# A change to a kernel

A Trainium2 kernel in raw Bass. Each change is traced through the code before it is run; then its result is given, and at the end why.

## The inputs

From the reference program:

~~~python
kernel_name = 'mk_seq_preln_d1_jaxref_r8_7ce3b1'
~~~

The reference program's inputs, by name, type and shape:

~~~text
L0_attn_x: float32 [4, 1024, 128]
L0_attn_Wqkv: float32 [128, 384]
L0_attn_Wout: float32 [128, 128]
L0_ffn_group_centroids: float32 [8, 128]
L0_ffn_expert_centroids: float32 [32, 128]
L0_ffn_bias: float32 [32]
L0_ffn_wg: float32 [32, 128, 256]
L0_ffn_wu: float32 [32, 128, 256]
L0_ffn_wd: float32 [32, 256, 128]
L0_ffn_sg: float32 [128, 256]
L0_ffn_su: float32 [128, 256]
L0_ffn_sd: float32 [256, 128]
~~~

## The kernel

This version passes the check below. Parts that the changes do not touch are left out, as marked.

~~~python
from collections import namedtuple
from contextlib import ExitStack
import concourse.bass as bass
from concourse import mybir
F32 = mybir.dt.float32
F32R = mybir.dt.float32r
BF16 = mybir.dt.bfloat16
U32 = mybir.dt.uint32
ALU = mybir.AluOpType
ACT = mybir.ActivationFunctionType
AX = mybir.AxisListType
P = 128
H, DH, WIN = 16, 8, 64
# ... lines 14 to 19 left out
PEN_ROW = 7 * DH
NU = H // 4
NEG = -1e30
NE, NGR, TOPG, TOPK = 32, 8, 4, 4
EPG = NE // NGR
FF = 256
# ... lines 26 to 29 left out
def constants(N, T):
    import numpy as np
    cap = max(1, int(N / NE * TOPK * 1.25))
    p = np.arange(P)
    theta = (1.0 / np.float32(10000.0) ** (np.arange(HALF, dtype=np.float32) / np.float32(HALF))).astype(np.float32)
    pos = (np.arange(N) % T).astype(np.float32)
    freq = (pos[:, None] * theta[None, :]).astype(np.float32)
    per_tile = lambda a: a.reshape(N // P, P, HALF).transpose(1, 0, 2).reshape(P, -1)
    pen = np.zeros((P, N // P), np.float32)
    pen[PEN_ROW::STRIP, ::T // P] = NEG
    kb = np.arange(P)[None, :]
    qb = np.arange(WIN)[:, None]
    comb = np.zeros((P, P), np.float32)
    comb[:WIN] = np.where((kb > qb) & (kb <= qb + WIN), 0.0, NEG)
    head_rows = np.zeros((P, H), np.float32)
    for part in range(3):
        head_rows[WIN + part * H:WIN + (part + 1) * H] = np.eye(H)
    fields = {
# ... lines 48 to 50 left out
        "ident": np.eye(P),
        "before": (p[:, None] < p[None, :]),
        "maskq": np.where((kb > p[:, None] % WIN) & (kb <= p[:, None] % WIN + WIN), 0.0, NEG),
        "comb": comb,
        "head_rows": head_rows,
        "eye2": np.concatenate([np.eye(P)[:, :WIN], np.eye(P)[:, :WIN]], 1),
        "numbers": np.tile(np.arange(NE), (P, 1)),
        "pair": ((np.arange(N // P)[None, :, None] * P + p[:, None, None]) * TOPK + np.arange(TOPK)).reshape(P, -1),
# ... lines 59 to 64 left out
def block_kernel(nc, x, w_qkv, w_out, group_c, expert_c, bias, w_g, w_u, w_d, s_g, s_u, s_d, const, out, where, cap):
    BT, T, D = x.shape
    N = BT * T
    NT = N // P
    NSLOT = NE * cap
    ST = cap // P
    SPAN = P + WIN
    ROW = D + 1
# ... lines 73 to 79 stand in the diff
    slots_d = nc.dram_tensor("expert_slots", [NSLOT, ROW], F32, kind="Internal").ap()
    pairs_d = nc.dram_tensor("pair_results", [N * TOPK, D], F32, kind="Internal").ap()
    slots_v = slots_d.rearrange("(e p j) c -> e p (j c)", p=P, j=ST)
    pairs_v = pairs_d.rearrange("(t p k) d -> t p (k d)", p=P, k=TOPK)
    with ExitStack() as ctx:
        def sb(name, shape, dt=F32):
            return ctx.enter_context(nc.sbuf_tensor(name, shape, dt))
        def sem(name):
            return ctx.enter_context(nc.semaphore(name))
        bank = [ctx.enter_context(nc.psum_tensor(f"bank{i}", [P, 512], F32)) for i in range(8)]
        x_all = sb("x_all", [P, NT, D])
        xfT_all = sb("xfT_all", [P, N])
        gates = sb("gates", [P, NT, TOPK])
        cst = sb("cst", [P, const.shape[1]])
        def field(name):
            at, n = where[name]
            return cst[:, at:at + n]
        cos = field("cos").rearrange("p (t i) -> p t i", i=HALF)
        sin = field("sin").rearrange("p (t i) -> p t i", i=HALF)
        pen = field("pen")
        ident = field("ident")
        numbers = field("numbers")
        pair = field("pair").rearrange("p (t k) -> p t k", k=TOPK)
        wqkv = sb("wqkv", [P, 3 * D])
        wout = sb("wout", [P, D])
        ident_b = sb("ident_b", [P, P], BF16)
        before_b = sb("before_b", [P, P], BF16)
        ones_b = sb("ones_b", [P, P], BF16)
        maskq_b = sb("maskq_b", [P, P], BF16)
        comb_st = sb("comb_st", [P, H, P], BF16)
        comb_mv = sb("comb_mv", [P, 2, P], BF16)
        cent = sb("cent", [NGR + NE, D])
        cent_sq = sb("cent_sq", [NGR + NE, D])
        cent_n = sb("cent_n", [NGR + NE, 4])
        centT = sb("centT", [P, NGR + NE])
# ... lines 115 to 123 left out
        xn = sb("xn", [P, 2, D])
        xnT = sb("xnT", [P, 2, P])
        ra = sb("ra", [P, 2 * D])
        rb = sb("rb", [P, 2 * D])
        rr = sb("rr", [P, 2, 2 * D])
        r1 = sb("r1", [P, 2 * D])
        qk = sb("qk", [P, 2, 2, H, 8, DH], BF16)
        qT = sb("qT", [P, 2, NG, P], BF16)
        kT = sb("kT", [P, 2, NG, SPAN], BF16)
        v_cur = sb("v_cur", [P, 2, H, 32])
        v_mix = sb("v_mix", [P, 2, H, 32])
        mx = sb("mx", [P, 2, H])
        nm = sb("nm", [P, H])
        mp = sb("mp", [P, 2, 3, H], BF16)
        pt = sb("pt", [P, 2, NU, 512])
        pvT = sb("pvT", [P, 2, 512])
        rec = sb("rec", [P, H])
        on = sb("on", [P, 2, D])
        oT = sb("oT", [P, 2, P])
        xfe = sb("xfe", [P, 2, TOPK, ROW])
        xfT = sb("xfT", [P, 2, P])
        sc = sb("sc", [P, NGR + NE])
# ... lines 146 to 149 left out
        geq = sb("geq", [P, NGR, TOPG])
        gsel = sb("gsel", [P, NGR])
        gpen = sb("gpen", [P, NGR])
        em8 = sb("em8", [P, 8])
        ei8 = sb("ei8", [P, 8], U32)
        ed4 = sb("ed4", [P, 2, TOPK])
        ex4 = sb("ex4", [P, 2, TOPK])
        exs = sb("exs", [P, 2, 1])
        exr = sb("exr", [P, 1])
        oh = sb("oh", [P, TOPK, NE])
        msel = sb("msel", [P, 2, NE], BF16)
        macc = sb("macc", [P, 2, NE], BF16)
        ohp = sb("ohp", [P, TOPK, NE])
        posk = sb("posk", [P, TOPK])
        keep = sb("keep", [P, TOPK])
        slotf = sb("slotf", [P, TOPK])
        slotf2 = sb("slotf2", [P, TOPK])
        sidx = sb("sidx", [P, 2, TOPK], U32)
        sgw = sb("sgw", [P, FF])
        suw = sb("suw", [P, FF])
        sdw = sb("sdw", [P, 2, D])
        wgu = sb("wgu", [P, 2, 2, FF])
        wdn = sb("wdn", [P, 2, 2, D])
        sact = sb("sact", [P, 2, 2, 512])
        fill = sb("fill", [P, ST, ROW])
        xg = sb("xg", [P, 2, ST, ROW])
        wgu_parts = sb("wgu_parts", [P, 2, 2, 2, FF], F32R)
        xgT_parts = sb("xgT_parts", [P, 2, 2, cap], F32R)
        hact = sb("hact", [P, 2, 2, cap])
# ... lines 179 to 187 stand in the diff
        xfT_done xfT_evac xfT_kept router_done sc_ready route gate_exp gate_done sel_ready acc_ready pos_done
        pos_read slots slot_ready sh_gu sh_act sh_mul sh_down sh_added
        xgT_done xgT_hi xgT_lo wgu_hi wgu_lo gu_done h_act h_mul down_done y_evac ypair_ready yidx_ready comb_step stored""".split()
        S = namedtuple("Semaphores", names)(*[sem(n) for n in names])
        dispatched = [sem(f"dispatched{b}") for b in range(2)]
        wgu_arrived = [sem(f"wgu_arrived{b}") for b in range(2)]
# ... lines 194 to 200 stand in the diff
        def hold(eng):
            eng.nop(nofuse=True)
        def attention_steps(eng, step):
            FIRST = 6
            LAST = FIRST + (NT - 1 - FIRST) // 2 * 2
            def straight(tau):
                step(tau, *[tile_of((tau - k) // 2, (tau - k) % 2) if 0 <= tau - k < NT else None
                            for k in range(-1, 5)])
            for tau in range(-1, FIRST):
                straight(tau)
            with eng.Fori(0, (LAST - FIRST) // 2) as i:
# ... lines 212 to 214 left out
            for tau in range(LAST, NT + 4):
                straight(tau)
        def lagged_steps(eng, step, count, ahead):
# ... lines 218 to 224 left out
            with eng.Fori(0, (LAST - FIRST) // 2) as i:
# ... lines 226 to 229 left out
        def shared_steps(step, start, end):
            for m in range(start, end + 1):
                step(tile_of(m // 2, m % 2) if m < end else None,
                     tile_of((m - 1) // 2, (m - 1) % 2) if m > start else None)
        block = ctx.enter_context(nc.Block())
        @block.sync
# ... lines 236 to 241 stand in the diff
            def load_wdn(e, c):
                sp.dma_start(wdn[:, c], w_d[e].rearrange("(h p) n -> p h n", p=P)).then_inc(wdn_arrived[c], 16)
            def load_slots(e, c):
                sp.dma_start(xg[:, c].rearrange("p j c -> p (j c)"), slots_v[e]).then_inc(xg_arrived[c], 16)
            sp.wait_ge(S.fill_done, 2)
            with sp.Fori(0, NE) as e:
                sp.dma_start(slots_v[e], fill[:, :, :].rearrange("p j c -> p (j c)")).then_inc(S.filled, 16)
            sp.wait_ge(S.zero_done, 1)
            with sp.Fori(0, NT) as t:
                sp.dma_start(pairs_v[t], rload[:, 0].rearrange("p k d -> p (k d)")).then_inc(S.zeroed, 16)
# ... lines 252 to 254 left out
            for b in range(2):
                sp.wait_ge(dispatched[b], 16 * TOPK * (NT // 2))
            for e in range(2):
                load_slots(e, e)
            def reload(e, c):
                sp.wait_ge(S.xgT_done, 2 * (e - 1))
                sp.wait_ge(S.ypair_ready, e - 1)
                load_slots(e, c)
                sp.wait_ge(S.wgu_lo, e - 1)
                load_wgu(e, c)
            def reload_down(e, c):
                sp.wait_ge(S.down_done, e - 1)
                load_wdn(e, c)
            reload(2, 0)
            with sp.Fori(0, (NE - 4) // 2) as i:
# ... lines 270 to 272 left out
            reload(NE - 1, 1)
            reload_down(NE - 2, 0)
            reload_down(NE - 1, 1)
# ... lines 276 to 292 stand in the diff
            pool.wait_ge(S.cent_sum, 1)
            pool.wait_ge(S.cent_len, 1)
            g.tensor_scalar(cent_n[:, 1:2], cent_n[:, 0:1], 1e-24, None, ALU.max).then_inc(S.cent_len, 1)
            pool.wait_ge(S.cent_len, 2)
            g.tensor_tensor(cent_n[:, 2:3], cent_n[:, 1:2], mhalf[0:NGR + NE, 0:1], ALU.pow).then_inc(S.cent_len, 1)
            def step(tau, tn, tf, tp, ts, tw, tr):
                if tf is not None:
# ... lines 300 to 303 left out
                    g.tensor_tensor(rr[:, b], ra[:, :], rb[:, :], ALU.add).then_inc(S.rope_r, 1)
                if tr is not None:
                    pool.wait_ge(S.xfT_evac, tr.n + 1)
                    hold(pool)
                    g.tensor_copy(xfT_all[:, bass.ts(tr.n, P)], xfT[:, tr.b]).then_inc(S.xfT_kept, 1)
                if tw is not None or tn is not None:
# ... lines 310 to 315 left out
                    if isinstance(tau, int) and tau == -1:
                        pool.wait_ge(S.cent_len, 1)
                    g.tensor_tensor(pout[:, c, lo:hi], pin[:, c, lo:hi], mhalf[:, lo:hi], ALU.pow)\
                     .then_inc(S.pow_done, 1)
                if tf is not None:
                    pool.wait_ge(S.split_mid, 2 * tf.n + 2)
                    r = r1[:, :].rearrange("p (w h d) -> p w h d", w=2, h=H)
                    g.tensor_tensor(qk[:, tf.b, 0, :, 2, :], r[:, 0], qk[:, tf.b, 0, :, 4, :], ALU.subtract)\
                     .then_inc(S.split_lo, 1)
                    g.tensor_tensor(qk[:, tf.b, 1, :, 6, :], r[:, 1], qk[:, tf.b, 1, :, 4, :], ALU.subtract)\
                     .then_inc(S.split_lo, 1)
                if tw is not None:
                    wait(pool, dispatched[tw.b], 16 * TOPK * tw.half)
                    hold(pool)
                    g.tensor_copy(xfe[:, tw.b, :, D:ROW], pair[:, bass.ds(tw.n, 1), :].rearrange("p o k -> p k o"))\
                     .then_inc(S.xfe_id, 1)
                if tr is not None:
                    if isinstance(tr.n, int) and tr.n == 0:
                        pool.wait_ge(S.filled, 16 * NE)
# ... lines 335 to 339 left out
                    for k in range(TOPK):
                        g.indirect_dma_start(
                            out=slots_d, out_offset=bass.IndirectOffsetOnAxis(ap=sidx[:, tr.b, k:k + 1], axis=0),
# ... lines 343 to 345 left out
            pool.wait_ge(S.zeroed, 16 * NT)
            with pool.Fori(0, NE // 2) as i:
                for c in range(2):
# ... lines 349 to 352 left out
                    for j in range(ST):
                        g.indirect_dma_start(
                            out=pairs_d, out_offset=bass.IndirectOffsetOnAxis(ap=yidx[:, c, j:j + 1], axis=0),
                            in_=yout[:, c, j, :], in_offset=None, bounds_check=N * TOPK - 1,
                            oob_is_err=False).then_inc(y_sent[c], 16)
        @block.scalar
        def _(act):
            a = nc.scalar
            act.dma_start(cent[0:NGR, :], group_c).then_inc(S.cent_loaded, 16)
            act.dma_start(cent[NGR:NGR + NE, :], expert_c).then_inc(S.cent_loaded, 16)
            act.dma_start(wqkv[:, :], w_qkv).then_inc(S.attn_w_loaded, 16)
# ... lines 364 to 375 stand in the diff
                    wait(act, S.router_done, tr.n - 1)
                    wait(act, S.xfT_kept, tr.n - 1)
                    a.copy(xfT[:, tr.b], bank[4][:, 3 * D:3 * D + P]).then_inc(S.xfT_evac, 1)
                if tf is not None:
                    act.wait_ge(S.xnT_done, tf.n + 1)
                    wait(act, S.qkv_done, tf.n - 1)
                    a.copy(xnT[:, tf.b], bank[3][:, 2 * P:3 * P]).then_inc(S.xnT_evac, 1)
                if tp is not None:
# ... lines 384 to 386 left out
                    a.copy(kT[:, tp.b, :, WIN:SPAN], bank[6][:, :].bitcast(BF16).rearrange("p (g t) -> p g t", g=NG))\
                     .then_inc(S.kT_evac, 1)
                if tr is not None:
                    act.wait_ge(S.xf_ready, tr.n + 1)
                    a.copy(xfe[:, tr.b, 1:TOPK, 0:D], xfe[:, tr.b, 0:1, 0:D].broadcast_to([P, TOPK - 1, D]))\
                     .then_inc(S.xf_copied, 1)
                if tw is not None:
                    act.wait_ge(S.oT_done, tw.n + 1)
                    wait(act, S.wout_done, tw.n - 1)
                    a.copy(oT[:, tw.b], bank[3][:, 0:P]).then_inc(S.oT_evac, 1)
# ... lines 397 to 402 stand in the diff
                               rr[:, tf.b, w * D:(w + 1) * D].rearrange("p (h d) -> p h d", h=H)
                               .unsqueeze(2).broadcast_to([P, H, 3, DH])).then_inc(S.split_hi, 1)
                def exponentials(u):
# ... lines 406 to 420 left out
                if ts is not None:
                    act.wait_ge(S.pv_done, ts.n + 1)
                    wait(act, S.pvT_done, ts.n - 1)
                    a.copy(pvT[:, ts.b], bank[7][:, :]).then_inc(S.pv_evac, 1)
                if tp is not None:
                    act.wait_ge(S.mT_done, tp.n + 1)
                    wait(act, S.p2_scores, NU * (tp.n - 1))
                    a.copy(comb_mv[WIN:WIN + 3 * H, tp.b, :], bank[1][:, :].bitcast(BF16)[0:3 * H, 0:P])\
                     .then_inc(S.mT_evac, 1)
                if tf is not None:
                    b = tf.b
                    v = bank[4][:, 2 * D:3 * D].rearrange("p (h d) -> p h d", h=H)
# ... lines 433 to 435 left out
                    a.copy(v_cur[:, b, :, 0:DH], v).then_inc(S.v_evac, 1)
                    a.copy(v_mix[WIN:P, b, :, 0:DH], v[0:WIN]).then_inc(S.v_evac, 1)
                    if not isinstance(tf.n, int) or tf.n:
                        act.wait_ge(S.v_evac, 2 * tf.n)
                        a.copy(v_mix[0:WIN, b, :, 0:DH], v_cur[WIN:P, 1 - b, :, 0:DH]).then_inc(S.v_prev, 1)
                    wait(act, S.p2_scores, NU * (tf.n - 1))
                    act.wait_ge(S.qkT_done, 2 * tf.n + 1)
                    a.copy(qT[:, b], bank[5][:, :].bitcast(BF16).rearrange("p (g t) -> p g t", g=NG))\
                     .then_inc(S.qT_evac, 1)
            attention_steps(act, step)
            def shared_step(m, _):
                if m is not None:
                    for h in range(2):
                        act.wait_ge(S.sh_gu, 4 * m.n + (2 * h + 1))
                        wait(act, S.sh_down, m.n - 1)
                        a.activation(sact[:, m.b, h], bank[h][:, :], ACT.Silu).then_inc(S.sh_act, 1)
            shared_steps(shared_step, 0, SHARED_EARLY)
            def expert_step(en, e, ed):
# ... lines 454 to 458 left out
                if en is not None:
                    act.wait_ge(wgu_arrived[en.b], 32 * (en.half + 1))
                    wait(act, S.gu_done, 8 * (en.n - 1))
                    a.copy(wgu_parts[:, en.b, 0], wgu[:, en.b]).then_inc(S.wgu_hi, 1)
# ... lines 463 to 465 left out
                if ed is not None:
                    act.wait_ge(S.down_done, ed.n + 1)
                    wait(act, y_sent[ed.b], 16 * ST * ed.half)
                    a.copy(yout[:, ed.b, 0:4], bank[6][:, :].rearrange("p (j d) -> p j d", d=D))\
                     .then_inc(S.y_evac, 1)
                    a.copy(yout[:, ed.b, 4:ST], bank[7][:, 0:D].rearrange("p (j d) -> p j d", d=D))\
# ... lines 472 to 475 left out
            shared_steps(shared_step, SHARED_EARLY, N // 512)
            with act.Fori(0, NT // 2) as i:
                act.wait_ge(S.comb_step, 2 * TOPK * (i + 1))
                act.dma_start(out_v[:, bass.ds(2 * i, 2), :], x_all[:, bass.ds(2 * i, 2), :]).then_inc(S.stored, 16)
            act.wait_ge(S.stored, 16 * NT // 2)
# ... lines 481 to 492 stand in the diff
                    bk = bank[u % 2]
                    wait(pe, S.p1_reduced, NU * tp.n + (u - 1) if not isinstance(tp.n, int) or tp.n else u - 1)
                    if u == 1:
                        wait(pe, S.mT_evac, tp.n)
                    mm(bk[:, :].rearrange("p (c j) -> p c j", c=4), ident_b[:, :],
                       maskq_b[:, :].unsqueeze(1).broadcast_to([P, 4, P]), start=True, stop=False,
                       skip_group_check=True)
                    rows = slice(STRIP * s, STRIP * (s + 1))
                    for hb in range(2):
                        for c in range(4):
                            last = mm(bk[hb * WIN:(hb + 1) * WIN, c * P:(c + 1) * P],
                                      qT[rows, tp.b, g4 + c, hb * WIN:(hb + 1) * WIN],
                                      kT[rows, tp.b, g4 + c, hb * WIN:hb * WIN + P], start=False, stop=(c == 3),
                                      skip_group_check=True)
                    last.then_inc(S.p1_scores, 1)
                def second_scores(u):
                    s, g4 = u % NS, u // NS * 4
                    bk = bank[2 + u % 2]
                    wait(pe, S.exp_done, NU * ts.n + (u - 1) if not isinstance(ts.n, int) or ts.n else u - 1)
                    for c in range(4):
                        mm(bk[:, c * P:(c + 1) * P], comb_st[0:WIN + 3 * H, NS * (g4 + c) + s, :],
                           comb_mv[0:WIN + 3 * H, ts.b, :], start=(c == 0), stop=False, skip_group_check=True)
                    rows = slice(STRIP * s, STRIP * (s + 1))
                    for c in range(4):
                        for hb in range(2):
                            at = c * P + hb * WIN
                            last = mm(bk[:, at:at + WIN], kT[rows, ts.b, g4 + c, hb * WIN:hb * WIN + P],
                                      qT[rows, ts.b, g4 + c, hb * WIN:(hb + 1) * WIN], start=False,
                                      stop=(c == 3 and hb == 1), skip_group_check=True)
                    last.then_inc(S.p2_scores, 1)
                def weighted_values(u):
                    pe.wait_ge(S.exp_done, NU * ts.n + (u + 1))
                    for c in range(4):
                        h = NS * (u // NS * 4 + c) + u % NS
                        for hb in range(2):
                            vals = (v_cur if hb else v_mix)[:, ts.b, h, :]
                            at = c * P + hb * WIN
                            to = h // 4 * P + hb * WIN
                            last = mm(bank[7][32 * (h % 4):32 * (h % 4 + 1), to:to + WIN], vals,
                                      pt[:, ts.b, u, at:at + WIN], start=True, stop=True)
                    return last
                def transposed_parts(t, w):
# ... lines 535 to 537 left out
                    for gg in range(NG):
                        last = nc.tensor.transpose(
                            bank[5 + w][:, :].bitcast(BF16)[:, gg * P:(gg + 1) * P],
                            qk[:, t.b, w, NS * gg:NS * (gg + 1)].rearrange("p h c d -> p (h c d)"),
                            ident_b[:, :])
                    last.then_inc(S.qkT_done, 1)
                if tr is not None:
                    pe.wait_ge(S.xf_ready, tr.n + 1)
                    pe.wait_ge(S.v_evac, min(2 * (tr.n + 4), 2 * NT) if isinstance(tr.n, int) else 2 * (tr.n + 4))
                    nc.tensor.transpose(bank[4][:, 3 * D:3 * D + P], xfe[:, tr.b, 0, 0:D], ident[:, :])\
                      .then_inc(S.xfT_done, 1)
                if tf is not None:
                    pe.wait_ge(S.xn_ready, tf.n + 1)
                    wait(pe, S.exp_done, NU * (tf.n - 2))
                    nc.tensor.transpose(bank[3][:, 2 * P:3 * P], xn[:, tf.b], ident[:, :]).then_inc(S.xnT_done, 1)
# ... lines 553 to 555 left out
                if tr is not None:
                    pe.wait_ge(S.xfT_evac, tr.n + 1)
                    pe.wait_ge(S.pv_evac, min(tr.n + 2, NT) if isinstance(tr.n, int) else tr.n + 2)
                    mm(bank[7][:, 0:NGR + NE], xfT[:, tr.b], centT[:, :], start=True, stop=True)\
                      .then_inc(S.router_done, 1)
                if tf is not None:
                    pe.wait_ge(S.xnT_evac, tf.n + 1)
                    wait(pe, S.v_evac, 2 * tf.n)
# ... lines 564 to 569 stand in the diff
                    wait(pe, S.k_prev, tp.n)
                    first_scores(0)
                if tw is not None:
                    pe.wait_ge(S.onorm, tw.n + 1)
                    if tf is not None:
                        pe.wait_ge(S.xnT_evac, tf.n + 1)
                    nc.tensor.transpose(bank[3][:, 0:P], on[:, tw.b], ident[:, :]).then_inc(S.oT_done, 1)
# ... lines 577 to 596 left out
                if tr is not None:
                    pe.wait_ge(S.sel_ready, tr.n + 1)
                    wait(pe, S.acc_ready, tr.n)
                    pe.wait_ge(S.kT_evac, min(tr.n + 4, NT) if isinstance(tr.n, int) else tr.n + 4)
                    wait(pe, S.pos_read, tr.n)
                    mm(bank[6][:, P:P + NE], before_b[:, :], msel[:, tr.b], start=True, stop=False)
                    mm(bank[6][:, P:P + NE], ones_b[:, :], macc[:, tr.b], start=False, stop=True)\
# ... lines 604 to 613 left out
                if tp is not None:
# ... lines 615 to 617 left out
                    nc.tensor.transpose(bank[1][:, :].bitcast(BF16)[0:3 * H, 0:P],
# ... lines 619 to 630 left out
            pe.wait_ge(S.w_loaded, 16 * 3)
            pe.wait_ge(S.mT_evac, NT)
            pe.wait_ge(S.v_evac, 2 * NT)
            pe.wait_ge(S.pos_read, NT)
            pe.wait_ge(S.xfT_kept, NT)
            pe.wait_ge(S.x1_ready, NT)
            def shared_step(m, md):
                if m is not None:
                    for h in range(2):
                        cols = slice(h * P, (h + 1) * P)
                        wait(pe, S.sh_act, 2 * m.n + (h - 1) if not isinstance(m.n, int) or m.n else 0)
                        mm(bank[h][:, :], sgw[:, cols], xfT_all[:, bass.ts(m.n, 512)], start=True, stop=True)\
                          .then_inc(S.sh_gu, 1)
                        wait(pe, S.sh_mul, 2 * m.n + (h - 1) if not isinstance(m.n, int) or m.n else 0)
                        mm(bank[2 + h][:, :], suw[:, cols], xfT_all[:, bass.ts(m.n, 512)], start=True, stop=True)\
                          .then_inc(S.sh_gu, 1)
                if md is not None:
                    pe.wait_ge(S.sh_mul, 2 * md.n + 2)
                    wait(pe, S.sh_added, md.n - 1)
                    for j in range(4):
                        for h in range(2):
                            last = mm(bank[4 + md.b][:, j * D:(j + 1) * D], sact[:, md.b, h, j * P:(j + 1) * P],
                                      sdw[:, h, :], start=(h == 0), stop=(h == 1))
                    last.then_inc(S.sh_down, 1)
            shared_steps(shared_step, 0, SHARED_EARLY)
            pe.wait_ge(S.sh_added, SHARED_EARLY)
            def expert_step(en, e, ed):
                def gate_up(ch):
                    for h in range(2):
                        for w in range(2):
                            wait(pe, (S.h_act, S.h_mul)[w],
                                 4 * e.n + (2 * ch + h - 1) if not isinstance(e.n, int) or e.n else 2 * ch + h - 1)
# ... lines 663 to 668 left out
                if en is not None:
                    pe.wait_ge(xg_arrived[en.b], 16 * (en.half + 1))
                    wait(pe, S.xgT_lo, 2 * en.n)
                    for j in range(ST):
                        tt = nc.tensor.transpose(bank[j // 4][:, j % 4 * P:(j % 4 + 1) * P], xg[:, en.b, j, 0:D],
                                                 ident[:, :])
# ... lines 675 to 681 left out
                if ed is not None:
# ... lines 683 to 685 left out
                    for j in range(ST):
                        for h in range(2):
                            last = mm(bank[6 + j // 4][:, j % 4 * D:(j % 4 + 1) * D],
# ... lines 689 to 693 left out
            lagged_steps(pe, expert_step, NE, True)
            pe.wait_ge(S.h_act, 4 * NE)
            pe.wait_ge(S.h_mul, 4 * NE)
            shared_steps(shared_step, SHARED_EARLY, N // 512)
# ... lines 698 to 735 stand in the diff
                    s, g4 = u % NS, u // NS * 4
                    dve.wait_ge(S.p1_scores, NU * tp.n + (u + 1))
                    v.tensor_reduce(m[:, g4:g4 + 4, s], bank[u % 2][:, :].rearrange("p (c j) -> p c j", c=4),
                                    AX.X, ALU.max).then_inc(S.p1_reduced, 1)
                R = 12
                by_group = lambda ap: ap.rearrange("p (g e) -> p g e", g=NGR)
                row = lambda t: x_all[:, bass.ds(t.n, 1), :].rearrange("p o d -> p (o d)")
                pv = bank[2][:, :].rearrange("p (h d) -> p h d", h=H)
                def weight_sums():
                    dve.wait_ge(S.pvT_done, tw.n + 1)
                    wait(dve, S.onorm, tw.n)
                    v.reciprocal(rec[:, :], pv[:, :, DH]).then_inc(S.recip, 1)
                def over_sums():
                    dve.wait_ge(S.recip, tw.n + 1)
                    wait(dve, S.oT_done, tw.n - 1)
                    v.tensor_tensor(on[:, tw.b].rearrange("p (h d) -> p h d", h=H), pv[:, :, 0:DH],
                                    rec[:, :].unsqueeze(2).broadcast_to([P, H, DH]), ALU.mult).then_inc(S.onorm, 1)
                def add_attention():
                    dve.wait_ge(S.wout_done, tw.n + 1)
                    v.tensor_tensor(row(tw), row(tw), bank[3][:, P:2 * P], ALU.add).then_inc(S.x1_ready, 1)
# ... lines 756 to 763 left out
                def second_var():
                    dve.wait_ge(S.ln2, 6 * tw.n + 2)
                    v.tensor_scalar(pin[:, tw.b, 1:2], mv2[:, tw.b, 1:2], EPS, None, ALU.add).then_inc(S.ln2, 1)
# ... lines 767 to 769 left out
                def length_b():
                    dve.wait_ge(S.ln2, 6 * tw.n + 4)
                    v.tensor_scalar(ve[:, 1:2], ve[:, 0:1], mv2[:, tw.b, 1:2], float(D), ALU.mult, ALU.mult)\
# ... lines 773 to 776 left out
                def second_norm():
                    dve.wait_ge(S.pow_done, tau + 2)
                    wait(dve, dispatched[tw.b], 16 * TOPK * tw.half)
                    wait(dve, S.xfT_done, tw.n - 1)
                    v.tensor_scalar(xfe[:, tw.b, 0, 0:D], row(tw),
                                    mv2[:, tw.b, 0:1], pout[:, tw.b, 1:2], ALU.subtract, ALU.mult)\
                     .then_inc(S.xf_ready, 1)
                def first_stats():
                    if isinstance(tn.n, int) and tn.n == 4:
                        dve.wait_ge(S.x_loaded, 16)
# ... lines 787 to 791 left out
                def first_var():
                    dve.wait_ge(S.ln1, 3 * tn.n + 2)
                    v.tensor_scalar(pin[:, tn.b, 0:1], mv1[:, tn.b, 1:2], EPS, None, ALU.add).then_inc(S.ln1, 1)
                def first_norm():
                    dve.wait_ge(S.pow_done, tau + 2)
                    wait(dve, S.xnT_done, tn.n - 1)
                    v.tensor_scalar(xn[:, tn.b], row(tn), mv1[:, tn.b, 0:1], pout[:, tn.b, 0:1], ALU.subtract,
                                    ALU.mult).then_inc(S.xn_ready, 1)
                def rotate(part):
# ... lines 801 to 803 left out
                    stn = sin[:, bass.ds(tf.n, 1), :].broadcast_to([P, 2 * H, HALF])
                    if part == 0:
                        dve.wait_ge(S.qkv_done, tf.n + 1)
                        wait(dve, S.rope_r, tf.n)
                        v.tensor_tensor(ra[:, :].rearrange("p (m i) -> p m i", i=HALF),
                                        bank[4][:, 0:2 * D].rearrange("p (m i) -> p m i", i=HALF), ct,
                                        ALU.mult).then_inc(S.rope_ab, 1)
                    elif part == 1:
                        v.scalar_tensor_tensor(zb[:, :, 0], z[:, :, 1], -1.0, stn, ALU.mult, ALU.mult)\
                         .then_inc(S.rope_ab, 1)
                    else:
                        v.tensor_tensor(zb[:, :, 1], z[:, :, 0], stn, ALU.mult).then_inc(S.rope_ab, 1)
                def rest():
                    dve.wait_ge(S.split_hi, 2 * tf.n + 2)
                    wait(dve, S.split_lo, 2 * tf.n)
                    v.tensor_tensor(r1[:, :].rearrange("p (m d) -> p m d", d=DH),
                                    rr[:, tf.b].rearrange("p (m d) -> p m d", d=DH),
                                    qk[:, tf.b, :, :, 0, :].rearrange("p w h d -> p (w h) d"), ALU.subtract)\
                     .then_inc(S.split_rest, 1)
                def middle(w):
                    dve.wait_ge(S.split_rest, tf.n + 1)
                    src = r1[:, w * D:(w + 1) * D].rearrange("p (h d) -> p h d", h=H)
                    v.tensor_copy(qk[:, tf.b, w, :, (Q_MID, K_MID)[w], :],
                                  src.unsqueeze(2).broadcast_to([P, H, 2, DH])).then_inc(S.split_mid, 1)
                def earlier_keys():
                    if not isinstance(tp.n, int) or tp.n:
                        dve.wait_ge(S.kT_evac, tp.n)
                        wait(dve, S.p2_scores, NU * (tp.n - 1))
                        v.tensor_scalar(kT[:, tp.b, :, 0:WIN], kT[:, 1 - tp.b, :, P:SPAN],
                                        pen[:, bass.ds(tp.n, 1)], None, ALU.add).then_inc(S.k_prev, 1)
# ... lines 834 to 839 left out
                def minus_hi():
                    dve.wait_ge(S.p1_reduced, NU * tp.n + NU)
                    wait(dve, S.mT_done, tp.n - 1)
                    v.tensor_scalar(mp[:, tp.b, 0], mx[:, tp.b], -1.0, None, ALU.mult).then_inc(S.negm, 1)
                def minus_rest():
                    dve.wait_ge(S.negm, 4 * tp.n + 1)
                    v.scalar_tensor_tensor(nm[:, :], mx[:, tp.b], -1.0, mp[:, tp.b, 0], ALU.mult,
# ... lines 847 to 853 left out
                def scores():
                    dve.wait_ge(S.router_done, tr.n + 1)
                    v.tensor_scalar(sc[:, :], bank[7][:, 0:NGR + NE], pout[:, tr.b, 2:3], None, ALU.mult)\
# ... lines 857 to 862 stand in the diff
                    dve.wait_ge(S.route, R * tr.n + 2)
                    hold(dve)
                    v.max_index(gi8[:, :], gm8[:, :], sc[:, 0:NGR]).then_inc(S.route, 1)
                def groups_c():
                    dve.wait_ge(S.route, R * tr.n + 3)
                    v.tensor_tensor(geq[:, :, :], numbers[:, 0:NGR].unsqueeze(2).broadcast_to([P, NGR, TOPG]),
                                    gi8[:, 0:TOPG].unsqueeze(1).broadcast_to([P, NGR, TOPG]), ALU.is_equal)\
                     .then_inc(S.route, 1)
                def groups_d():
                    dve.wait_ge(S.route, R * tr.n + 4)
                    v.tensor_reduce(gsel[:, :], geq[:, :, :], AX.X, ALU.add).then_inc(S.route, 1)
                def masked_a():
                    dve.wait_ge(S.route, R * tr.n + 5)
                    v.tensor_scalar(gpen[:, :], gsel[:, :], 1e9, -1e9, ALU.mult, ALU.add).then_inc(S.route, 1)
                    v.tensor_tensor(by_group(es2[:, :]), by_group(es[:, :]),
                                    gsel[:, :].unsqueeze(2).broadcast_to([P, NGR, EPG]), ALU.mult)\
                     .then_inc(S.route, 1)
                def masked_b():
                    dve.wait_ge(S.route, R * tr.n + 7)
                    v.tensor_tensor(by_group(es[:, :]), by_group(es2[:, :]),
                                    gpen[:, :].unsqueeze(2).broadcast_to([P, NGR, EPG]), ALU.add)\
# ... lines 884 to 888 left out
                def experts_b():
# ... lines 890 to 892 left out
                    v.tensor_scalar(ed4[:, tr.b], em8[:, 0:TOPK], em8[:, 0:1], None, ALU.subtract)\
                     .then_inc(S.route, 1)
                    v.max_index(ei8[:, :], em8[:, :], es[:, :]).then_inc(S.route, 1)
                def marks_a():
                    dve.wait_ge(S.route, R * tr.n + 11)
                    v.tensor_tensor(oh[:, :, :], numbers.unsqueeze(1).broadcast_to([P, TOPK, NE]),
                                    ei8[:, 0:TOPK].unsqueeze(2).broadcast_to([P, TOPK, NE]), ALU.is_equal)\
                     .then_inc(S.route, 1)
                def marks_b():
                    dve.wait_ge(S.route, R * tr.n + 12)
                    wait(dve, S.pos_done, tr.n - 1)
                    with nc.allow_low_precision("marks are 0 or 1"):
                        v.tensor_reduce(msel[:, tr.b], oh[:, :, :].rearrange("p k e -> p e k"), AX.X, ALU.add)\
                         .then_inc(S.sel_ready, 1)
                def totals():
                    dve.wait_ge(S.pos_done, tr.n + 1)
                    v.tensor_tensor(macc[:, 1 - tr.b], macc[:, tr.b], msel[:, tr.b], ALU.add).then_inc(S.acc_ready, 1)
                def positions_a():
                    dve.wait_ge(S.pos_done, tr.n + 1)
                    v.tensor_tensor(ohp[:, :, :], oh[:, :, :],
                                    bank[6][:, P:P + NE].unsqueeze(1).broadcast_to([P, TOPK, NE]), ALU.mult)\
                     .then_inc(S.pos_read, 1)
                def positions_b():
                    dve.wait_ge(S.pos_read, tr.n + 1)
                    v.tensor_reduce(posk[:, :], ohp[:, :, :], AX.X, ALU.add).then_inc(S.slots, 1)
                def slots_a():
                    dve.wait_ge(S.slots, 4 * tr.n + 1)
                    v.tensor_scalar(keep[:, :], posk[:, :], float(cap), None, ALU.is_lt).then_inc(S.slots, 1)
                    v.scalar_tensor_tensor(slotf[:, :], ei8[:, 0:TOPK], float(cap), posk[:, :], ALU.mult,
                                           ALU.add).then_inc(S.slots, 1)
# ... lines 923 to 926 left out
                def slots_c():
                    dve.wait_ge(S.slots, 4 * tr.n + 4)
                    wait(dve, dispatched[tr.b], 16 * TOPK * tr.half)
                    v.tensor_scalar(sidx[:, tr.b], slotf2[:, :], OOB, None, ALU.add).then_inc(S.slot_ready, 1)
# ... lines 931 to 933 left out
                def gates_b():
                    dve.wait_ge(S.gate_done, 2 * tr.n + 1)
                    v.scalar_tensor_tensor(gates[:, bass.ds(tr.n, 1), :].rearrange("p o k -> p (o k)"), ex4[:, tr.b],
                                           exr[:, :], keep[:, :], ALU.mult, ALU.mult).then_inc(S.gate_done, 1)
# ... lines 938 to 982 left out
                at(tp, minus_lo)
                at(tn, first_norm)
                at(tw, second_norm)
# ... lines 986 to 991 stand in the diff
                    for h in range(2):
                        dve.wait_ge(S.sh_act, 2 * m.n + (h + 1))
                        dve.wait_ge(S.sh_gu, 4 * m.n + (2 * h + 2))
                        v.tensor_tensor(sact[:, m.b, h], sact[:, m.b, h], bank[2 + h][:, :], ALU.mult)\
                         .then_inc(S.sh_mul, 1)
                if md is not None:
                    dve.wait_ge(S.sh_down, md.n + 1)
                    xs = x_all[:, bass.ds(4 * md.n, 4), :]
# ... lines 1000 to 1005 stand in the diff
                        dve.wait_ge(S.h_act, 4 * e.n + (2 * ch + h + 1))
                        dve.wait_ge(S.gu_done, 8 * e.n + (4 * ch + 2 * h + 2))
                        hs = hact[:, e.b, h, ch * CH:(ch + 1) * CH]
                        v.tensor_tensor(hs, hs, bank[4 + h][:, 0:CH], ALU.mult).then_inc(S.h_mul, 1)
# ... lines 1010 to 1013 left out
                if en is not None:
                    dve.wait_ge(xg_arrived[en.b], 16 * (en.half + 1))
                    wait(dve, S.yidx_ready, en.n - 1)
                    v.tensor_copy(ypair[:, en.b], xg[:, en.b, :, D]).then_inc(S.ypair_ready, 1)
# ... lines 1018 to 1029 left out
                if en is not None:
                    dve.wait_ge(S.wgu_hi, en.n + 1)
                    v.tensor_tensor(wgu_parts[:, en.b, 1], wgu[:, en.b], wgu_parts[:, en.b, 0].bitcast(F32),
                                    ALU.subtract).then_inc(S.wgu_lo, 1)
# ... lines 1034 to 1054 stand in the diff
    import numpy as _np
    import concourse.bacc as _bacc
    from concourse import mybir as _mybir
    from concourse.bass_utils import run_bass_kernel_spmd as _run
# ... lines 1059 to 1072 left out
~~~

## The check

Each version is built for the chip and then run in the instruction-level simulator with its race detector on. The run must end, and the outputs must be finite and agree with the reference within bounds. A version can fail by a data race, a semaphore race, a deadlock, NaN or inf, wrong values, a read of memory that it has not written, or a refusal by the build. The simulator fills memory that was never written with NaN and refuses most reads of bytes that still belong to an earlier tile.

## Change 1, to the kernel above

~~~diff
--- before.py
+++ after.py
@@ -73,7 +73,9 @@
     OOB = float(1 << 20)
     QK_SCALE = float(DH) ** -0.5
     CH = cap // 2
-    SHARED_EARLY = N // 1024
+    SHARED_EARLY = 2
+    NR = 8
+    COMB_EARLY = 4 * (N // 512 - SHARED_EARLY - 2)
     assert D == P and cap % P == 0 and NT % 2 == 0 and H * DH == D
     x_v = x.rearrange("b (t p) d -> p (b t) d", p=P)
     out_v = out.rearrange("b (t p) d -> p (b t) d", p=P)
@@ -179,9 +181,9 @@
         yout = sb("yout", [P, 2, ST, D])
         ypair = sb("ypair", [P, 2, ST])
         yidx = sb("yidx", [P, 2, ST], U32)
-        rload = sb("rload", [P, 4, TOPK, D])
+        rload = sb("rload", [P, NR, TOPK, D])
         names = """const_loaded x_first x_loaded attn_w_loaded w_loaded cent_loaded fill_done zero_done filled zeroed
-        cent_sum cent_len cent_unit centT_done centT_evac casts
+        cent_sum cent_len cent_unit centT_done centT_evac casts comb_cast fills
         ln1 ln2 pow_done xn_ready xnT_done xnT_evac qkv_done rope_ab rope_r v_evac
         v_prev split_hi split_rest split_mid split_lo qkT_done qT_evac kT_evac k_prev p1_scores p1_reduced negm mT_done mT_evac
         p2_scores exp_done pv_done pv_evac pvT_done recip onorm oT_done oT_evac wout_done x1_ready xf_ready xf_copied xfe_id
@@ -194,7 +196,7 @@
         wdn_arrived = [sem(f"wdn_arrived{b}") for b in range(2)]
         xg_arrived = [sem(f"xg_arrived{b}") for b in range(2)]
         y_sent = [sem(f"y_sent{b}") for b in range(2)]
-        r_arrived = [sem(f"r_arrived{b}") for b in range(4)]
+        r_arrived = [sem(f"r_arrived{b}") for b in range(NR // 2)]
         def wait(eng, s, value):
             if not (isinstance(value, int) and value < 1):
                 eng.wait_ge(s, value)
@@ -236,6 +238,11 @@
         def _(sp):
             sp.dma_start(cst[:, :], const).then_inc(S.const_loaded, 16)
             sp.dma_start(x_all[:, 0:4, :], x_v[:, 0:4, :]).then_inc(S.x_first, 16)
+            sp.wait_ge(S.attn_w_loaded, 16)
+            sp.dma_start(x_all[:, 4:NT, :], x_v[:, 4:NT, :]).then_inc(S.x_loaded, 16)
+            sp.dma_start(sgw[:, :], s_g).then_inc(S.w_loaded, 16)
+            sp.dma_start(suw[:, :], s_u).then_inc(S.w_loaded, 16)
+            sp.dma_start(sdw[:, :, :], s_d.rearrange("(c p) n -> p c n", c=2)).then_inc(S.w_loaded, 16)
             def load_wgu(e, c):
                 sp.dma_start(wgu[:, c, 0], w_g[e]).then_inc(wgu_arrived[c], 16)
                 sp.dma_start(wgu[:, c, 1], w_u[e]).then_inc(wgu_arrived[c], 16)
@@ -276,17 +283,27 @@
             for b in range(2):
                 sp.wait_ge(y_sent[b], 16 * ST * (NE // 2))
             sp.wait_ge(S.zeroed, 16 * NT)
-            for c in range(4):
-                sp.dma_start(rload[:, c].rearrange("p k d -> p (k d)"), pairs_v[c]).then_inc(r_arrived[c], 16)
-            with sp.Fori(0, NT // 4 - 1) as i:
-                for c in range(4):
-                    sp.wait_ge(S.comb_step, 4 * TOPK * i + TOPK * (c // 2 * 2 + 2) - (1 - c % 2))
-                    sp.dma_start(rload[:, c].rearrange("p k d -> p (k d)"), pairs_v[4 * i + (c + 4)])\
-                      .then_inc(r_arrived[c], 16)
+            pairs_in = pairs_d.rearrange("(t p k) d -> p t (k d)", p=P, k=TOPK)
+            def load_results(q, c):
+                sp.dma_start(rload[:, 2 * c:2 * c + 2].rearrange("p t k d -> p t (k d)"),
+                             pairs_in[:, bass.ds(2 * q, 2), :]).then_inc(r_arrived[c], 16)
+            for c in range(NR // 2):
+                load_results(c, c)
+            with sp.Fori(0, NT // NR - 1) as i:
+                for c in range(NR // 2):
+                    sp.wait_ge(S.comb_step, NR * TOPK * i + 2 * TOPK * (c + 1))
+                    load_results((NR // 2) * i + (NR // 2 + c), c)
         @block.gpsimd
         def _(pool):
             g = nc.gpsimd
             g.memset(mhalf[:, :], -0.5).then_inc(S.cent_len, 1)
+            g.memset(qk[:, :, :, :, :, :], 0.0).then_inc(S.fills, 1)
+            g.memset(v_cur[:, :, :, :], 0.0).then_inc(S.fills, 1)
+            g.memset(v_mix[:, :, :, :], 0.0).then_inc(S.fills, 1)
+            pool.wait_ge(S.fills, 3)
+            g.memset(qk[:, :, 0, :, 7, 0:1], 1.0).then_inc(S.fills, 1)
+            g.memset(v_cur[:, :, :, DH:DH + 1], 1.0).then_inc(S.fills, 1)
+            g.memset(v_mix[:, :, :, DH:DH + 1], 1.0).then_inc(S.fills, 1)
             g.memset(fill[:, :, 0:D], 0.0).then_inc(S.fill_done, 1)
             g.memset(fill[:, :, D:ROW], OOB).then_inc(S.fill_done, 1)
             g.memset(rload[:, 0], 0.0).then_inc(S.zero_done, 1)
@@ -364,12 +381,12 @@
             act.dma_start(wout[:, :], w_out).then_inc(S.attn_w_loaded, 16)
             act.dma_start(bias_b[:, :], bias.rearrange("(o e) -> o e", o=1).broadcast_to([P, NE]))\
                .then_inc(S.attn_w_loaded, 16)
-            act.dma_start(x_all[:, 4:NT, :], x_v[:, 4:NT, :]).then_inc(S.x_loaded, 16)
-            act.dma_start(sgw[:, :], s_g).then_inc(S.w_loaded, 16)
-            act.dma_start(suw[:, :], s_u).then_inc(S.w_loaded, 16)
-            act.dma_start(sdw[:, :, :], s_d.rearrange("(c p) n -> p c n", c=2)).then_inc(S.w_loaded, 16)
             act.wait_ge(S.cent_loaded, 32)
             a.activation(cent_sq[:, :], cent[:, :], ACT.Square, accum_out=cent_n[:, 0:1]).then_inc(S.cent_sum, 1)
+            act.wait_ge(S.const_loaded, 16)
+            a.copy(comb_st[0:WIN], field("comb")[0:WIN].unsqueeze(1).broadcast_to([WIN, H, P])).then_inc(S.comb_cast, 1)
+            a.copy(comb_st[WIN:WIN + 3 * H], field("head_rows")[WIN:WIN + 3 * H].unsqueeze(2)
+                   .broadcast_to([3 * H, H, P])).then_inc(S.comb_cast, 1)
             def step(tau, tn, tf, tp, ts, tw, tr):
                 if tr is not None:
                     act.wait_ge(S.xfT_done, tr.n + 1)
@@ -397,6 +414,8 @@
                 def high_parts(w):
                     if tf is not None:
                         act.wait_ge(S.rope_r, tf.n + 1)
+                        if isinstance(tf.n, int) and tf.n == 0:
+                            act.wait_ge(S.fills, 6)
                         wait(act, S.qkT_done, 2 * (tf.n - 1))
                         wait(act, S.split_lo, 2 * (tf.n - 1))
                         a.copy(qk[:, tf.b, w, :, (Q_HI, K_HI)[w], :],
@@ -481,12 +500,8 @@
         @block.tensor
         def _(pe):
             mm = nc.tensor.matmul
-            pe.wait_ge(S.casts, 15)
-            pe.wait_ge(S.cent_unit, 1)
-            nc.tensor.transpose(bank[0][:, 0:NGR + NE], cent_sq[:, :], ident[0:NGR + NE, 0:NGR + NE])\
-              .then_inc(S.centT_done, 1)
+            pe.wait_ge(S.casts, 7)
             pe.wait_ge(S.attn_w_loaded, 16 * 3)
-            pe.wait_ge(S.centT_evac, 1)
             def step(tau, tn, tf, tp, ts, tw, tr):
                 def first_scores(u):
                     s, g4 = u % NS, u // NS * 4
@@ -564,6 +579,13 @@
                     if tr is not None:
                         pe.wait_ge(S.xfT_evac, tr.n + 1)
                     mm(bank[4][:, 0:3 * D], xnT[:, tf.b], wqkv[:, :], start=True, stop=True).then_inc(S.qkv_done, 1)
+                    if isinstance(tf.n, int) and tf.n == 0:
+                        pe.wait_ge(S.cent_unit, 1)
+                        nc.tensor.transpose(bank[0][:, 0:NGR + NE], cent_sq[:, :], ident[0:NGR + NE, 0:NGR + NE])\
+                          .then_inc(S.centT_done, 1)
+                        pe.wait_ge(S.fills, 6)
+                        pe.wait_ge(S.comb_cast, 2)
+                        pe.wait_ge(S.centT_evac, 1)
                 if tp is not None:
                     pe.wait_ge(S.qT_evac, tp.n + 1)
                     pe.wait_ge(S.kT_evac, tp.n + 1)
@@ -698,38 +720,19 @@
         @block.vector
         def _(dve):
             v = nc.vector
-            fills = [
-                v.memset(qk[:, :, :, :, :, :], 0.0),
-                v.memset(v_cur[:, :, :, :], 0.0),
-                v.memset(v_mix[:, :, :, :], 0.0),
-                v.memset(ones_b[:, :], 1.0),
-                v.memset(macc[:, 0], 0.0),
-            ]
-            for ins in fills:
-                ins.then_inc(S.casts, 1)
-            dve.wait_ge(S.casts, 3)
-            v.memset(qk[:, :, 0, :, 7, 0:1], 1.0).then_inc(S.casts, 1)
-            v.memset(v_cur[:, :, :, DH:DH + 1], 1.0).then_inc(S.casts, 1)
-            v.memset(v_mix[:, :, :, DH:DH + 1], 1.0).then_inc(S.casts, 1)
+            v.memset(ones_b[:, :], 1.0).then_inc(S.casts, 1)
+            v.memset(macc[:, 0], 0.0).then_inc(S.casts, 1)
             dve.wait_ge(S.const_loaded, 16)
             casts = [
                 v.tensor_copy(ident_b[:, :], ident),
                 v.tensor_copy(before_b[:, :], field("before")),
                 v.tensor_copy(maskq_b[:, :], field("maskq")),
-                v.tensor_copy(comb_st[0:WIN], field("comb")[0:WIN].unsqueeze(1).broadcast_to([WIN, H, P])),
-                v.tensor_copy(comb_st[WIN:WIN + 3 * H],
-                              field("head_rows")[WIN:WIN + 3 * H].unsqueeze(2).broadcast_to([3 * H, H, P])),
                 v.tensor_copy(comb_mv[0:WIN], field("eye2")[0:WIN].unsqueeze(1).broadcast_to([WIN, 2, P])),
                 v.tensor_copy(kT[:, 0, :, 0:WIN], pen[:, 0:1].unsqueeze(2).broadcast_to([P, NG, WIN])),
             ]
             for ins in casts:
                 ins.then_inc(S.casts, 1)
-            dve.wait_ge(S.cent_len, 3)
-            v.tensor_scalar(cent_sq[:, :], cent[:, :], cent_n[:, 2:3], None, ALU.mult).then_inc(S.cent_unit, 1)
-            dve.wait_ge(S.centT_done, 1)
-            v.tensor_copy(centT[:, :], bank[0][:, 0:NGR + NE]).then_inc(S.centT_evac, 1)
             dve.wait_ge(S.x_first, 16)
-            dve.wait_ge(S.attn_w_loaded, 16 * 3)
             def step(tau, tn, tf, tp, ts, tw, tr):
                 def maxima(u):
                     m = mx[:, tp.b].rearrange("p (g s) -> p g s", s=NS)
@@ -857,6 +860,8 @@
                      .then_inc(S.sc_ready, 1)
                 def groups_a():
                     dve.wait_ge(S.sc_ready, tr.n + 1)
+                    if isinstance(tr.n, int) and tr.n == 0:
+                        dve.wait_ge(S.attn_w_loaded, 16 * 3)
                     v.tensor_tensor(es[:, :], sc[:, NGR:NGR + NE], bias_b[:, :], ALU.add).then_inc(S.route, 1)
                     v.max(gm8[:, :], sc[:, 0:NGR]).then_inc(S.route, 1)
                 def groups_b():
@@ -986,6 +991,11 @@
                 at(tr, slots_c)
                 at(tr, gates_a)
                 at(tr, gates_b)
+                if isinstance(tau, int) and tau == 0:
+                    dve.wait_ge(S.cent_len, 3)
+                    v.tensor_scalar(cent_sq[:, :], cent[:, :], cent_n[:, 2:3], None, ALU.mult).then_inc(S.cent_unit, 1)
+                    dve.wait_ge(S.centT_done, 1)
+                    v.tensor_copy(centT[:, :], bank[0][:, 0:NGR + NE]).then_inc(S.centT_evac, 1)
             attention_steps(dve, step)
             def shared_step(m, md):
                 if m is not None:
@@ -1000,6 +1010,17 @@
                     v.tensor_tensor(xs, xs, bank[4 + md.b][:, :].rearrange("p (t d) -> p t d", d=D), ALU.add)\
                      .then_inc(S.sh_added, 1)
             shared_steps(shared_step, 0, SHARED_EARLY)
+            def combine(q, c, turn):
+                dve.wait_ge(r_arrived[c], 16 * (turn + 1))
+                for k in range(TOPK):
+                    for h in range(2):
+                        t = 2 * q + h
+                        xt = x_all[:, bass.ds(t, 1), :].rearrange("p o d -> p (o d)")
+                        if k:
+                            dve.wait_ge(S.comb_step, 2 * TOPK * q + (2 * k - 1 + h))
+                        gk = gates[:, bass.ds(t, 1), k:k + 1].rearrange("p o k -> p (o k)")
+                        v.scalar_tensor_tensor(xt, rload[:, 2 * c + h, k], gk, xt, ALU.mult, ALU.add)\
+                         .then_inc(S.comb_step, 1)
             def expert_step(en, e, ed):
                 def times_up(ch):
                     for h in range(2):
@@ -1034,21 +1055,20 @@
                 if e is not None:
                     times_up(1)
             lagged_steps(dve, expert_step, NE, True)
-            shared_steps(shared_step, SHARED_EARLY, N // 512)
+            def shared_and_combine(m, md):
+                shared_step(m, md)
+                if md is not None and md.n > SHARED_EARLY and md.n < N // 512 - 1:
+                    q = 2 * (md.n - SHARED_EARLY - 1)
+                    dve.wait_ge(S.sh_added, md.n)
+                    combine(q, q % (NR // 2), q // (NR // 2))
+                    combine(q + 1, (q + 1) % (NR // 2), (q + 1) // (NR // 2))
+            shared_steps(shared_and_combine, SHARED_EARLY, N // 512)
             dve.wait_ge(S.sh_added, N // 512)
-            with dve.Fori(0, NT // 4) as i:
-                for pair_c in ((0, 1), (2, 3)):
-                    for c in pair_c:
-                        dve.wait_ge(r_arrived[c], 16 * (i + 1))
-                    for k in range(TOPK):
-                        for c in pair_c:
-                            t = 4 * i + c
-                            xt = x_all[:, bass.ds(t, 1), :].rearrange("p o d -> p (o d)")
-                            if k:
-                                dve.wait_ge(S.comb_step, 4 * TOPK * i + (TOPK * pair_c[0] + 2 * k - 1 + c % 2))
-                            gk = gates[:, bass.ds(t, 1), k:k + 1].rearrange("p o k -> p (o k)")
-                            v.scalar_tensor_tensor(xt, rload[:, c, k], gk, xt, ALU.mult, ALU.add)\
-                             .then_inc(S.comb_step, 1)
+            for q in range(COMB_EARLY // 2, NR):
+                combine(q, q % (NR // 2), q // (NR // 2))
+            with dve.Fori(0, NT // NR - 2) as i:
+                for c in range(NR // 2):
+                    combine((NR // 2) * i + (NR + c), c, i + 2)
 _INS = ["L0_attn_x", "L0_attn_Wqkv", "L0_attn_Wout", "L0_ffn_group_centroids", "L0_ffn_expert_centroids",
         "L0_ffn_bias", "L0_ffn_wg", "L0_ffn_wu", "L0_ffn_wd", "L0_ffn_sg", "L0_ffn_su", "L0_ffn_sd"]
 def kernel(**inputs):
~~~

### Trace

1. The hunks in order.
 - Constants: SHARED_EARLY becomes 2; NR = 8 and COMB_EARLY are new.
 - `rload` grows from 4 to 8 tiles; semaphores `comb_cast` and `fills` are new; `r_arrived` keeps 4 entries.
 - SP: waits on `S.attn_w_loaded`, then issues the x_all, sgw, suw and sdw loads that left ACT.
 - SP: result loads fetch two tiles each; Pool takes the qk, v_cur and v_mix fills.
 - ACT: loses four DMAs, gains two comb_st casts and a fills wait in `high_parts`.
 - PE: start waits change; the centroid transpose into bank 0 moves into step 0.
 - DVE: fills and two casts go; centroid work goes to the end of step 0; bias wait goes to `groups_a`.
 - DVE: `combine` is new and runs partly between the late shared steps.

2. Sizes. `yout[:, ed.b, 4:ST]` takes one D-wide block of bank 7, so ST = 5, cap = 640, N = 4096, NT = 32, N // 512 = 8. COMB_EARLY = 4*(8-2-2) = 16. rload is 8*4*128*4 = 16384 bytes per partition, 8 KiB more. The printed buffers come to roughly 186 KB of about 208 KiB; lines 115 to 123 and 146 to 149 are left out, so no exact total forms, and nothing printed points to an overflow.

3. Combine coverage. `shared_steps(shared_and_combine, 2, 8)` gives md.n = 2..7. The condition admits 3, 4, 5, 6, so q = 0, 2, 4, 6, each with q+1: pairs 0..7. `range(16 // 2, 8)` is empty. The Fori runs 32//8 - 2 = 2 trips with q = 4i+8+c, which is 8..15. All 16 pairs are covered once.

4. Does combine run before the shared result is in x_all? At md.n = 3 the tiles are 0..3, group 0, and `dve.wait_ge(S.sh_added, md.n)` asks for 3, so groups 0..2 have landed. At md.n = 6 the tiles are 12..15, group 3, with 6 demanded. The loop after that follows a wait for 8. Closed.

5. Chain within a pair: each combine adds 8 to comb_step. For k=1, h=0 the wait is 8q+1, meaning the k=0 write of tile 2q. For h=1 it is 8q+2. For k=3, h=1 it is 8q+6, the k=2 write of that tile. The adds on x_all are ordered. ACT's store waits 8*(i+1), the end of pair i.

6. Result slots. Trip i of SP waits 32i + 8(c+1), the end of pair 4i+c, then loads pair 4i+4+c into slot c. That makes 4 + 3*4 = 16 loads. DVE waits 16*(turn+1): pair 5 uses c=1, turn 1, 32; pair 15 uses c=3, turn 3, 64. One load is in flight per r_arrived semaphore, so no partial count arises. The zero source rload[:, 0] is guarded by `sp.wait_ge(S.zeroed, 16 * NT)`.

7. Can the early combine hang? r_arrived needs y_sent, which needs Pool scatters and y_evac from the expert loop. DVE has finished that loop, and none of these depends on late shared steps. PE's later matmuls wait on DVE, not the other way round for r_arrived. No cycle.

8. Fills on Pool. Three memsets raise fills to 3, Pool waits 3, and three ones-memsets reach 6. The Trainium skill says Pool instructions need a semaphore wait between cores; the wait is there and the memsets are legal SBUF writes. ACT waits 6 in `high_parts` for tile 0. Do v_cur copies on ACT precede this? The calls are in left-out lines 406 to 420 or 433 to 435; both precede `a.copy(v_cur...)`, so ACT has waited. DVE's `rest` and `middle` follow split_hi, Pool's split_lo follows split_mid, and PE waits 6 itself.

9. Casts: DVE increments casts by 2 + 5 = 7, matching PE's wait. comb_st is now written by ACT behind const_loaded, and PE waits comb_cast 2 before any second_scores. bias_b is read only in `groups_a`, after 48 for tile 0. `x_loaded` is still awaited at tn.n == 4.

10. Centroids in step 0. DVE waits cent_len 3 (memset, max, pow), writes cent_sq, and PE's transpose waits cent_unit. PE issues qkv_done first, so DVE's rotation, and through Pool and ACT its `rest`, can proceed before DVE reaches the centroid code. ACT's wait on qkT_done comes after its split copies. PE then waits centT_evac, before first_scores can write bank 0 at step 1. No cycle, and bank 0 is free.

11. The moved loads: `sp.wait_ge(S.attn_w_loaded, 16)`. ACT issues three DMAs on that semaphore without a wait between them: wqkv, wout and bias_b, each +16, total 48. Which increment meets 16? The Trainium skill's DMA page says a DMA's engines post separate +1s, and completion is not FIFO per issuing engine; two in-flight DMAs sharing a semaphore can fill one another's count. So wout, bias_b or a mixture can satisfy 16 as well as wqkv.

12. Does anything order those three first? ACT's printed lines issue them back to back, and the other consumers wait for the full 48, where no ambiguity exists. Elsewhere the file waits for full counts (32 for cent_loaded, 48 for w_loaded) or keeps one semaphore per slot, as in r_arrived. Only this wait stops part-way. No SP data read depends on it, since the four loads write buffers unrelated to wqkv, so values stay right; but the check counts a wait that different increments can meet as a failure.

13. Weighing. The combine counts, bank reuse, fills and centroid move close on quoted waits. The remaining fault is the wait for 16 of 48 on attn_w_loaded, present on every schedule because all three DMAs are outstanding. It comes early in the run. The forecast is a semaphore race; the doubt is whether the detector accepts a pacing wait over DMAs of one queue.

Verdict before the run: it fails with a semaphore race (chance of passing: 30 in 100).

### Result

The version failed with a semaphore race.

~~~text
SemaphoreRace: SP (I-55) waits for semaphore $103 attn_w_loaded >= 16, which can be met by Activation (I-737) (incremented it to 16) and also by Activation (I-739) (incremented it to 48): on hardware the wait may pass after either.
~~~

## Trying a fix

Steps 11 and 12 already found this fault: SP (I-55) waits for 16 on `attn_w_loaded` while Activation's three unordered loads raise it to 48. A repair must name a count with one meaning; 48, as PE and `groups_a` use, needs no new semaphore.

~~~diff
--- before.py
+++ after.py
@@ -239,5 +239,5 @@
             sp.dma_start(cst[:, :], const).then_inc(S.const_loaded, 16)
             sp.dma_start(x_all[:, 0:4, :], x_v[:, 0:4, :]).then_inc(S.x_first, 16)
-            sp.wait_ge(S.attn_w_loaded, 16)
+            sp.wait_ge(S.attn_w_loaded, 16 * 3)
             sp.dma_start(x_all[:, 4:NT, :], x_v[:, 4:NT, :]).then_inc(S.x_loaded, 16)
             sp.dma_start(sgw[:, :], s_g).then_inc(S.w_loaded, 16)
~~~

Three loads of 16 make 48, so no increment is left over and no subset of the loads can satisfy the wait. ACT issues all three without waiting for SP, so the wait cannot deadlock, and the four moved loads still follow the attention weights. The printed waits on `fills`, `comb_cast`, `r_arrived` and `comb_step` recount cleanly. The remaining risk is a fault hidden behind this early stop, in left-out lines or in the space total. Chance of passing: 86 in 100.

The patched version passed the check.

The run confirms that a wait for the full 48 removes the race and that it hid no second fault that the check finds; the patched version was not run on a chip. The patch cures the fault. The four moved loads now also wait for wout and bias_b; with a semaphore of its own for the wqkv load, SP could wait for that load alone.

## Why change 1 failed

The rule that decides the case comes from the check, which refuses a wait that different increments can meet. The Trainium skill on DMA agrees: completion is not FIFO per issuing engine, and DMAs in flight on one semaphore can fill each other's count. The passing kernel was protected because its PE and DVE waits asked for `16 * 3`, which only all three loads can give.

By the code a chip would not be harmed: the wait only paces SP's loads into x_all tiles 4 onward, sgw, suw and sdw, none of which depends on wqkv, and their readers wait on `x_loaded` and `w_loaded`. Not run on a chip.

The trace in hindsight. The forecast was right, and by the real cause, which step 11 found. The result settles step 13's doubt: the detector does not excuse a pacing wait over DMAs of one queue.

False: step 12, "Only this wait stops part-way". `pool.wait_ge(S.fills, 3)` stops at 3 of 6; it is safe because the later three increments are ordered after the wait, while the three DMAs have nothing between them.

Step 2's "roughly 186 KB" rested on left-out names and fields, and step 8's place for the `high_parts` calls on left-out lines. The trace named no second fault, and the patched version's run showed none.

To carry over. When a change adds a wait for part of a semaphore's total, check that each increment that the wait does not count is ordered after the wait, or after the increments that it counts. DMAs in flight together give neither order, so another load's increments can meet that count, even when the wait is only for pacing.
